# A change to a kernel

A Trainium2 kernel in raw Bass. Each change is traced through the code before it is run; then its result is given, and at the end why.

## The inputs

The reference program's inputs, by name, type and shape:

~~~text
x: float32 [2, 2048, 512]
cond_2048: float32 [2, 1024]
mask_BxS_ik0: int32 [2, 2048]
L0_cond_norm_scale: float32 [512]
L0_cond_norm_bias: float32 [512]
L0_cond_Wq: float32 [512, 512]
L0_cond_bq: float32 [512]
L0_cond_Wk: float32 [512, 512]
L0_cond_bk: float32 [512]
L0_cond_Wv: float32 [512, 512]
L0_cond_bv: float32 [512]
L0_cond_film_emb_W: float32 [1024, 1024]
L0_cond_film_emb_b: float32 [1024]
L0_cond_film_norm_scale: float32 [512]
L0_cond_film_norm_bias: float32 [512]
L0_cond_film_out_W: float32 [512, 512]
L0_cond_film_out_b: float32 [512]
~~~

## The kernel

This version passes the check below. Parts that the changes do not touch are left out, as marked.

~~~python
import concourse.bass as bass
from concourse import mybir
from contextlib import ExitStack
F32 = mybir.dt.float32
F32R = mybir.dt.float32r
I32 = mybir.dt.int32
ALU = mybir.AluOpType
ACT = mybir.ActivationFunctionType
AX = mybir.AxisListType
P = 128
HEADS = 16
LN_EPS = 1e-5
NEG = -3.0e38
MAX_FLOOR = -1.0e38
def cond_block(nc, x, emb, mask, ns, nb, wq, bq, wk, bk, wv, bv, wf, bf, fs, fb, wo, bo, out):
    B, SEQ, D = x.shape
    E = emb.shape[1]
    TILES = SEQ // P
    C = D // P
    DH = D // HEADS
    HB = P // DH
    EC = E // P
    YC = DH + 1
    GW = HB * YC
    BANK = 512
    x_t = x.rearrange("b (p i) d -> b i p d", i=TILES)
    out_t = out.rearrange("b (p i) d -> b i p d", i=TILES)
    wf_t = wf.rearrange("(p c) n -> c p n", c=EC)
    with ExitStack() as ctx:
        def sb(name, shape, dt=F32):
            return ctx.enter_context(nc.sbuf_tensor(name, shape, dt))
        def sem(name):
            return ctx.enter_context(nc.semaphore(name))
        PS = ctx.enter_context(nc.psum_tensor("PS", [P, 8, BANK], F32))
        Wh = {w: sb(f"W{w}_high", [P, C, D], F32R) for w in "kqvo"}
        Wl = {w: sb(f"W{w}_low", [P, C, D], F32R) for w in "kqvo"}
        z32 = sb("z32", [P, TILES, D])
        k32 = sb("k32", [P, TILES, D])
        eq = sb("eq", [P, TILES, D])
        xs = sb("xs", [P, 2, D])
        zT_h = sb("zT_high", [P, 2, C, P], F32R)
        zT_l = sb("zT_low", [P, 2, C, P], F32R)
        ek_h = sb("ek_high", [P, 2, D], F32R)
        ek_l = sb("ek_low", [P, 2, D], F32R)
        z_h = sb("z_high", [P, 2, D], F32R)
        z_l = sb("z_low", [P, 2, D], F32R)
# ... lines 47 to 62 stand in the diff
        VROWS = len(VECS) * C + C
        vec_c = sb("vec_c", [P, VROWS])
        ns_c, nb_c, bv_c, fs_c, fb_c = (vec_c[:, n * C:(n + 1) * C] for n in range(5))
        bf_c = vec_c[:, 5 * C:VROWS]
        cv_c = sb("cv_c", [P, C])
        emb_wide = sb("emb_zero", [P, EC, 1, B])
        mask_i = sb("mask_i", [P, B, TILES], I32)
        mneg = sb("mask_neg", [P, B, TILES])
        emb_s = sb("emb_s", [P, B, EC])
        emb_g = sb("emb_g", [P, EC, B])
        emb_hl = sb("emb_high_low", [P, EC, 4, B], F32R)
        emb_now = sb("emb_now", [P, 2, 4 * B], F32R)
# ... lines 75 to 91 stand in the diff
        yn = z32[:, 4:6, :]
        s32 = z32[:, 6:8, :]
        xb = z32[:, 8:10, :]
# ... lines 95 to 98 left out
        x_in = [sem("x_in_0"), sem("x_in_1")]
        w_in = {w: [sem(f"w{w}_in_{c}") for c in range(C if w in "kq" else 1)] for w in "kqvo"}
        bkq_in, vec_in, emb_in, mask_in, bo_in = (sem(n) for n in ("bkq_in", "vec_in", "emb_in", "mask_in", "bo_in"))
        wf_in = [sem("wf_in_0"), sem("wf_in_1")]
        wf_high, wf_low, emb_s1, embT_ready, film_mm, film_out = (
            sem(n) for n in ("wf_high", "wf_low", "emb_split", "emb_now_s", "film_mm", "film_out"))
        wv_scaled, wv_low = sem("wv_scaled"), sem("wv_low")
# ... lines 106 to 119 stand in the diff
        g_blk, den_done, rden_ready, gn_ready, gt_done, gth_ready, gtl_ready, at_done, r32_s, rh_s, r_ready = (
            sem(n) for n in ("g_blk", "den_done", "rden_ready", "gn_ready", "gt_done", "gth_ready", "gtl_ready",
                             "at_done", "r32_s", "rh_s", "r_ready"))
        te_done, eTh_ready, eTl_ready, y_done, rq_s, y_evac, mv2_ready, ve2_s, rstd2_ready, yn_ready = (
            sem(n) for n in ("te_done", "eTh_ready", "eTl_ready", "y_done", "rq_s", "y_evac", "mv2_ready",
                             "ve2_s", "rstd2_ready", "yn_ready"))
        ts_done, silu_ready, sh_ready, sl_ready, o_done, xb_ready, o_ready = (
            sem(n) for n in ("ts_done", "silu_ready", "sh_ready", "sl_ready", "o_done", "xb_ready", "o_ready"))
        def need(eng, s, value):
            if not isinstance(value, int) or value > 0:
                eng.wait_ge(s, value)
        def pipeline(eng, first, last, lo, hi, stages, extra={}):
            def step(s):
                if extra.get(s):
                    extra[s]()
                for offset, fn in stages:
                    if 0 <= s + offset < TILES:
                        fn(s + offset, (s + offset) % 2)
            for s in range(first, lo):
                step(s)
            with eng.Fori(lo // 2, hi // 2) as pair:
                for u in range(2):
                    for offset, fn in stages:
                        fn(pair * 2 + (u + offset), (u + offset) % 2)
# ... lines 144 to 149 stand in the diff
            def load_x(b, i, u):
                sp.dma_start(xs[:, u, :], x_t[b, i]).then_inc(x_in[u], 16)
            def load_w(w, src):
                src = src.rearrange("(c p) n -> p c n", p=P)
                if w in "kq":
                    for c in range(C):
                        sp.dma_start(w_raw[w][:, c, :], src[:, c, :]).then_inc(w_in[w][c], 16)
# ... lines 157 to 175 stand in the diff
                if b == 0:
                    for c in range(EC):
# ... lines 178 to 184 left out
                        sp.dma_start(z32[:, u, :], wf_t[c][:, 0:D]).then_inc(wf_in[u], 16)
                        sp.dma_start(k32[:, u, :], wf_t[c][:, D:2 * D]).then_inc(wf_in[u], 16)
                for i in range(2):
# ... lines 188 to 193 stand in the diff
                def reload(i, u):
                    sp.wait_ge(xb_ready, n0 + i - 1)
                    load_x(b, i, u)
# ... lines 197 to 201 left out
                        reload(pair * 2 + (u + 2), u)
                        store(pair * 2 + u, u)
# ... lines 204 to 210 stand in the diff
                sp.wait_ge(out_st[u], 16 * B * TILES // 2)
        @block.gpsimd
        def _(pool):
# ... lines 214 to 226 left out
            g.affine_select(out=same_head[:, :, :], in_=same_head[:, :, :], compare_op=ALU.is_ge, fill=0.0,
                            base=DH - 1, pattern=[[DH, HB], [0, DH]], channel_multiplier=-1).then_inc(head_s, 1)
            def w_low_parts(w, high):
                for c in range(C):
# ... lines 231 to 253 stand in the diff
                                    ALU.subtract).then_inc(zl_ready, 1)
                def sum_ek(i, u):
                    pool.wait_ge(ek_ready, n0 + i + 1)
# ... lines 257 to 262 stand in the diff
                z_low(1, 1)
                sum_ek(1, 1)
                with pool.Fori(1, TILES // 2) as pair:
# ... lines 266 to 268 left out
                def rstd_y(i, u):
                    pool.wait_ge(mv2_ready, n0 + i + 1)
                    g.tensor_tensor(mv[:, u, 1:2], mv[:, u, 1:2], eps_c[:, :], ALU.add).then_inc(ve2_s, 1)
                    pool.wait_ge(ve2_s, n0 + i + 1)
                    g.tensor_tensor(rstd[:, u:u + 1], mv[:, u, 1:2], half_pow[:, :], ALU.pow).then_inc(rstd2_ready, 1)
                def s_low(i, u):
                    pool.wait_ge(sh_ready, n0 + i + 1)
                    g.tensor_tensor(ek_l[:, u, :], s32[:, u, :], ek_h[:, u, :].bitcast(F32),
                                    ALU.subtract).then_inc(sl_ready, 1)
# ... lines 278 to 288 stand in the diff
            for n, vec in enumerate(VECS):
                rows = vec.shape[0] // P
                act.dma_start(vec_rows[n * C:n * C + rows, :], vec.rearrange("(c p) -> c p", p=P)).then_inc(vec_in, 16)
            act.dma_start(emb_s[:, :, :], emb.rearrange("b (p c) -> p b c", c=EC)).then_inc(emb_in, 16)
            act.dma_start(bkq_b["k"], bk.partition_broadcast(P)).then_inc(bkq_in, 16)
# ... lines 294 to 306 stand in the diff
                for c in range(C):
                    if w in "kq":
                        act.wait_ge(w_in[w][c], 16)
                        a.activation(Wh[w][:, c, :], w_raw[w][:, c, :], ACT.Copy,
                                     scale=ns_c[:, c:c + 1]).then_inc(w_high, 1)
                    else:
                        if w == "v":
                            act.wait_ge(wv_scaled, c + 1)
# ... lines 315 to 320 stand in the diff
                    act.wait_ge(t_done, n0 + i + 1)
                    need(act, q_done, n0 + i - 1)
                    a.activation(zT_h[:, u, :, :], PS[:, 4 + u, :].rearrange("p (c t) -> p c t", c=C),
                                 ACT.Copy).then_inc(zTh_ready, 1)
# ... lines 325 to 331 left out
                def eT_keep(i, u):
                    if isinstance(i, int):
                        act.wait_ge(te_done, n0 + i + 1)
                    a.activation(eq[:, i, :], PS[:, 6 + u, :], ACT.Copy).then_inc(te_kept, 1)
# ... lines 336 to 354 stand in the diff
                    z_keep(3, 1)
                def p1_step(i, u):
                    if not isinstance(i, int):
                        act.wait_ge(te_done, n0 + i - 1)
                    zT_high(i + 1, 1 - u)
                    exp_q(i - 1, 1 - u)
# ... lines 361 to 366 stand in the diff
                    if b == 0 and i == 4:
                        high_parts("o")
# ... lines 369 to 416 left out
                if b == 0:
                    act.wait_ge(film_mm, EC)
# ... lines 419 to 424 stand in the diff
                    act.wait_ge(o_ready, n0)
# ... lines 426 to 442 left out
                for j in range(C):
# ... lines 444 to 464 stand in the diff
                        act.wait_ge(film_ready, 2)
                    need(act, sl_ready, n0 + i - 1)
                    for c in range(C):
                        a.activation(s32[:, u, c * P:(c + 1) * P], PS[:, 6, c * P:(c + 1) * P], ACT.Silu,
                                     bias=filmB[:, c, b:b + 1], scale=filmA[:, c, b:b + 1]).then_inc(silu_ready, 1)
                def s_high(i, u):
# ... lines 471 to 500 stand in the diff
                    if w == "o":
                        v.tensor_tensor(Wl[w][:, c, :], w_raw[w][:, c, :], Wh[w][:, c, :].bitcast(F32),
                                        ALU.subtract).then_inc(w_low, 1)
                    else:
                        v.scalar_tensor_tensor(out=Wl[w][:, c, :], in0=w_raw[w][:, c, :], scalar=ns_c[:, c:c + 1],
                                               in1=Wh[w][:, c, :].bitcast(F32), op0=ALU.mult,
# ... lines 507 to 580 stand in the diff
                        zT_low(b, pair * 2 + (u + 1), 1 - u)
                        normalize(b, pair * 2 + (u + 2), u)
# ... lines 583 to 631 left out
                with dve.Fori(2 + (b == 0) * EC // 2, TILES // 2 - 1) as pair:
                    for u in range(2):
                        ek_split(pair * 2 + u, u)
# ... lines 635 to 640 stand in the diff
                    dve.wait_ge(gth_ready, C * b + j + 1)
                    v.tensor_tensor(z_l[:, j % 2, :], PS[:, 4 + (j + 1) % 2, :], z_h[:, j % 2, :].bitcast(F32),
# ... lines 643 to 666 left out
                if b == 0:
# ... lines 668 to 677 left out
                    v.scalar_tensor_tensor(out=filmB[:, :, :], in0=filmT_s[:, 0:C, :], scalar=1.0,
                                           in1=fb_c.unsqueeze(2).broadcast_to([P, C, B]), op0=ALU.add,
                                           op1=ALU.mult).then_inc(film_out, 1)
# ... lines 681 to 694 stand in the diff
                    v.reciprocal(rq[:, u, :].rearrange("p (k h) -> p k h", k=2), y_ps[:, :, :, DH]).then_inc(rq_s, 1)
                    dve.wait_ge(rq_s, n0 + i + 1)
                    need(dve, ts_done, n0 + i - 1)
                    v.tensor_tensor(y32[:, u, :].rearrange("p (k h e) -> p k h e", k=2, e=DH), y_ps[:, :, :, 0:DH],
                                    rq[:, u, :].rearrange("p (k h) -> p k h", k=2).unsqueeze(3)
                                    .broadcast_to([P, 2, HEADS // 2, DH]), ALU.mult).then_inc(y_evac, 1)
                    dve.wait_ge(y_evac, n0 + i + 1)
                    v.bn_stats(bst[:, u, :], y32[:, u, :])
                    dve.drain()
                    v.bn_aggr(mv[:, u, :], bst[:, u, :]).then_inc(mv2_ready, 1)
                def y_norm(i, u):
                    dve.wait_ge(rstd2_ready, n0 + i + 1)
                    v.tensor_scalar(yn[:, u, :], y32[:, u, :], mv[:, u, 0:1], rstd[:, u:u + 1], ALU.subtract,
                                    ALU.mult).then_inc(yn_ready, 1)
                def result(i, u):
                    dve.wait_ge(o_done, n0 + i + 1)
                    dve.wait_ge(xb_ready, n0 + i + 1)
# ... lines 712 to 719 stand in the diff
                nc.tensor.matmul(out_ps, lh, rh, start=start, stop=False)
                nc.tensor.matmul(out_ps, lh, rl, start=False, stop=False)
                return nc.tensor.matmul(out_ps, ll, rh, start=False, stop=stop)
            def transposes(bank, src):
# ... lines 724 to 739 stand in the diff
            transpose_z(0, 0, 0)
            for b in range(B):
                n0 = b * TILES
                def project_k(i, u):
                    pe.wait_ge(zTl_ready, n0 + i + 1)
                    need(pe, k_evac, n0 + i - 1)
                    for c in range(C):
                        last = three(PS[:, u, :], zT_h[:, u, c, :], zT_l[:, u, c, :], Wh["k"][:, c, :],
                                     Wl["k"][:, c, :], c == 0, c == C - 1)
# ... lines 749 to 759 stand in the diff
                    pe.wait_ge(eq_ready, n0 + i + 1)
# ... lines 761 to 768 stand in the diff
                            pe.wait_ge(zTl_ready, 1)
# ... lines 770 to 794 stand in the diff
                    project_q(1, 1)
                    pe.wait_ge(o_ready, n0)
                    pe.wait_ge(silu_ready, C * n0)
                def p1_step(i, u):
                    transpose_z(b, i + 1, 1 - u)
                    transpose_e(i - 2, u)
# ... lines 801 to 806 stand in the diff
                        p1_step(pair * 2 + u, u)
# ... lines 808 to 820 left out
                def gram(i, u, first=False, final=False):
                    pe.wait_ge(ekl_ready, n0 + i + 1)
                    pe.wait_ge(zl_ready, n0 + i + 1)
# ... lines 824 to 830 stand in the diff
                            last.then_inc(g_blk, 1)
                        if final and j == 1:
                            sum_rows()
                    last.then_inc(g_done, 1)
                def sum_rows():
# ... lines 836 to 842 stand in the diff
                    pe.wait_ge(wf_low, c + 1)
# ... lines 844 to 919 left out
                def project_out(i, u):
# ... lines 921 to 924 left out
                    for c in range(C):
                        cols = slice(c * P, (c + 1) * P)
# ... lines 927 to 934 stand in the diff
def kernel(**inputs):
# ... lines 936 to 948 left out
~~~

## The check

Each version is built for the chip and then run in the instruction-level simulator with its race detector on. The run must end, and the outputs must be finite and agree with the reference within bounds. A version can fail by a data race, a semaphore race, a deadlock, NaN or inf, wrong values, a read of memory that it has not written, or a refusal by the build. The simulator fills memory that was never written with NaN and refuses most reads of bytes that still belong to an earlier tile.

## Change 1, to the kernel above

~~~diff
--- before.py
+++ after.py
@@ -47,16 +47,15 @@
         R32 = sb("attnT32", [P, C, HB, YC])
         R_h = sb("attnT_high", [P, C, HB, YC], F32R)
         R_l = sb("attnT_low", [P, C, HB, YC], F32R)
-        cq_hl = sb("cq_high_low", [P, D], F32R)
-        spread = sb("spread", [P, P], F32R)
         colbuf = sb("colbuf", [P, D])
         ck_b = sb("ck_rows", [P, D])
+        cq_b = sb("cq_rows", [P, D])
         es = sb("exp_q", [P, D])
         M_b = PS[:, 5, :]
         bo_b = sb("bo_rows", [P, D])
         ident = sb("ident", [P, P])
         same_head = sb("same_head", [P, HB, DH])
-        ones = sb("ones", [P, 1])
+        ones = sb("ones", [P, P])
         half_pow = sb("half_pow", [P, 1])
         eps_c = sb("eps_c", [P, 1])
         VECS = (ns, nb, bv, fs, fb, bf)
@@ -75,17 +74,16 @@
         filmT_s = sb("film_cols", [P, 2 * C, B])
         filmA = sb("filmA", [P, C, B])
         filmB = sb("filmB", [P, C, B])
-        bst = sb("bn_parts", [P, 2, 6])
-        mv = sb("mean_var", [P, 2, 2])
-        rstd = sb("rstd", [P, 2])
+        bst = sb("bn_parts", [P, 4, 6])
+        mv = sb("mean_var", [P, 4, 2])
+        rstd = sb("rstd", [P, 4])
         qm = sb("q_max", [P, 2, HEADS])
         mcol = sb("k_max_col", [P, C])
         rden = sb("rden", [P, C])
         rq = sb("rq", [P, 2, HEADS])
         w_raw = {"k": k32[:, 8:12, :], "q": k32[:, 12:16, :], "v": eq[:, 8:12, :], "o": eq[:, 12:16, :]}
         bkq_b = {"k": z32[:, 8, :], "q": z32[:, 9, :]}
-        cq_b = z32[:, 10, :]
-        nbB = z32[:, 11, :].rearrange("p (c t) -> p c t", c=C)
+        nbW = {"k": z32[:, 4:8, :], "q": eq[:, 4:8, :], "v": k32[:, 4:8, :]}
         vec_rows = z32[0:VROWS, 12, 0:P]
         film = z32[0:2 * B, 12:14, :]
         y32 = z32[:, 2:4, :]
@@ -106,14 +104,16 @@
         out_st = [sem("out_st_0"), sem("out_st_1")]
         consts, pow_s, ident_s, head_s = sem("consts"), sem("pow_s"), sem("ident_s"), sem("head_s")
         w_high, w_low = sem("w_high"), sem("w_low")
-        vecT, vec_ready, nbB_s, cps_done, ckq_s, cv_s = sem("vecT"), sem("vec_ready"), sem("nb_wide_s"), sem("c_ps_done"), sem("ckq_s"), sem("cv_s")
+        vecT, vec_ready, nbW_s, nbsum_s, cps_done, ckq_s, cv_s = (
+            sem(n) for n in ("vecT", "vec_ready", "nb_times_w", "nb_sum", "c_ps_done", "ckq_s", "cv_s"))
+        next_in = [sem("next_x_in_0"), sem("next_x_in_1")]
         mneg_s, emb_ready, film_row, filmT, film_ready = (
             sem(n) for n in ("mneg_s", "emb_ready", "film_row", "filmT", "film_ready"))
         mv_ready, ve_s, rstd_ready, z_ready, z_kept, te_kept = (
             sem(n) for n in ("mv_ready", "ve_s", "rstd_ready", "z_ready", "z_kept", "te_kept"))
         t_done, zTh_ready, zTl_ready = sem("t_done"), sem("zTh_ready"), sem("zTl_ready")
-        k_done, k_evac, kmax_s, q_done, qmax_s, qsub_s, eq_ready = (
-            sem(n) for n in ("k_done", "k_evac", "kmax_s", "q_done", "qmax_s", "qsub_s", "eq_ready"))
+        k_done, k_evac, kmax_s, q_done, q_evac, qmax_s, qsub_s, eq_ready = (
+            sem(n) for n in ("k_done", "k_evac", "kmax_s", "q_done", "q_evac", "qmax_s", "qsub_s", "eq_ready"))
         mt1, mcol_s, mbig_s, mt2 = (sem(n) for n in ("mt1", "mcol_s", "mbig_s", "mt2"))
         ks_ready, ek_ready, ekh_s, ekl_ready, zh_ready, zl_ready, acc_s, g_done = (
             sem(n) for n in ("ks_ready", "ek_ready", "ekh_s", "ekl_ready", "zh_ready", "zl_ready", "acc_s", "g_done"))
@@ -144,6 +144,11 @@
             for s in range(hi, last):
                 step(s)
         P4_STEPS = (-3, TILES + 1, 4, TILES - 4)
+        LOADS = TILES - 1
+        def x_arrived(eng, b, i, u, p4):
+            eng.wait_ge(x_in[u], 16 * (b * LOADS + p4 * TILES // 2 + 1) + 8 * (i - u))
+        def z_at(b, i, u):
+            return z32[:, i, :] if b and isinstance(i, int) and i < 2 else xs[:, u, :]
         block = ctx.enter_context(nc.Block())
         @block.sync
         def _(sp):
@@ -157,19 +162,20 @@
                 else:
                     sp.dma_start(w_raw[w], src).then_inc(w_in[w][0], 16)
             load_x(0, 0, 0)
+            load_x(0, 1, 1)
             load_w("k", wk)
-            load_x(0, 1, 1)
             load_w("q", wq)
             load_w("v", wv)
             load_w("o", wo)
             for b in range(B):
                 n0 = b * TILES
                 def load_p1(i, u):
-                    need(sp, t_done, n0 + i - 1)
-                    need(sp, z_kept, n0 + i - 1)
+                    sp.wait_ge(t_done, n0 + i - 1)
+                    sp.wait_ge(z_kept, n0 + i - 1)
                     load_x(b, i, u)
-                for i in range(2, 4):
-                    load_p1(i, i % 2)
+                if b == 0:
+                    for i in range(2, 4):
+                        load_p1(i, i % 2)
                 with sp.Fori(2, TILES // 2) as pair:
                     for u in range(2):
                         load_p1(pair * 2 + u, u)
@@ -188,6 +194,13 @@
                     sp.wait_ge(t_done, n0 + TILES)
                     sp.wait_ge(z_kept, n0 + TILES)
                     load_x(b, i, i)
+                if b + 1 < B:
+                    sp.wait_ge(zh_ready, n0 + TILES)
+                    sp.wait_ge(zl_ready, n0 + TILES)
+                    if b == 0:
+                        sp.wait_ge(wf_low, EC)
+                    for i in range(2):
+                        sp.dma_start(z32[:, i, :], x_t[b + 1, i]).then_inc(next_in[i], 16)
                 def store(i, u):
                     sp.wait_ge(o_ready, n0 + i + 1)
                     sp.dma_start(out_t[b, i], ob[:, u, :]).then_inc(out_st[u], 16)
@@ -204,7 +217,7 @@
                 if b + 1 < B:
                     for i in range(2):
                         sp.wait_ge(xb_ready, n0 + TILES - 1 + i)
-                        load_x(b + 1, i, i)
+                        load_x(b + 1, 2 + i, i)
                 for i in range(TILES - 2, TILES):
                     store(i, i % 2)
             for u in range(2):
@@ -231,23 +244,46 @@
                     pool.wait_ge(w_high, high + c + 1)
                     g.tensor_tensor(Wl[w][:, c, :], w_raw[w][:, c, :], Wh[w][:, c, :].bitcast(F32),
                                     ALU.subtract).then_inc(wv_low, 1)
+            def nb_sum(n, w):
+                for c in range(1, C):
+                    pool.wait_ge(nbW_s, n * C + c + 1)
+                    if c > 1:
+                        pool.wait_ge(nbsum_s, n * (C - 1) + c - 1)
+                    g.tensor_tensor(nbW[w][:, 0, :], nbW[w][:, 0, :], nbW[w][:, c, :], ALU.add).then_inc(nbsum_s, 1)
             for b in range(B):
                 n0 = b * TILES
-                def rstd_p1(i, u):
+                def rstd_x(i, slot):
                     pool.wait_ge(mv_ready, n0 + i + 1)
-                    g.tensor_tensor(mv[:, u, 1:2], mv[:, u, 1:2], eps_c[:, :], ALU.add).then_inc(ve_s, 1)
+                    g.tensor_tensor(mv[:, slot, 1:2], mv[:, slot, 1:2], eps_c[:, :], ALU.add).then_inc(ve_s, 1)
                     pool.wait_ge(ve_s, n0 + i + 1)
-                    g.tensor_tensor(rstd[:, u:u + 1], mv[:, u, 1:2], half_pow[:, :], ALU.pow).then_inc(rstd_ready, 1)
-                for i in range(6):
-                    rstd_p1(i, i % 2)
-                if b == 0:
-                    w_low_parts("v", 2 * C)
-                    rstd_p1(6, 0)
-                    w_low_parts("o", 3 * C)
-                    rstd_p1(7, 1)
-                with pool.Fori(3 + (b == 0), TILES // 2) as pair:
+                    g.tensor_tensor(rstd[:, slot:slot + 1], mv[:, slot, 1:2], half_pow[:, :],
+                                    ALU.pow).then_inc(rstd_ready, 1)
+                def q_shift(i, u):
+                    pool.wait_ge(qmax_s, n0 + i + 1)
+                    q3 = eq[:, i, :].rearrange("p (h d) -> p h d", d=DH)
+                    g.tensor_tensor(q3, q3, qm[:, u, :].unsqueeze(2).broadcast_to([P, HEADS, DH]),
+                                    ALU.subtract).then_inc(qsub_s, 1)
+                if b == 0:
+                    rstd_x(0, 0)
+                    rstd_x(1, 1)
+                    nb_sum(0, "k")
+                    nb_sum(1, "q")
+                rstd_x(2, 0)
+                q_shift(0, 0)
+                rstd_x(3, 1)
+                if b == 0:
+                    nb_sum(2, "v")
+                q_shift(1, 1)
+                for i in range(2, 6):
+                    rstd_x(i + 2, i % 2)
+                    if b == 0 and i >= 4:
+                        w_low_parts("vo"[i - 4], (i - 2) * C)
+                    q_shift(i, i % 2)
+                with pool.Fori(3, TILES // 2 - 1) as pair:
                     for u in range(2):
-                        rstd_p1(pair * 2 + u, u)
+                        rstd_x(pair * 2 + (u + 2), u)
+                        q_shift(pair * 2 + u, u)
+                q_shift(TILES - 2, 0)
                 def z_low(i, u):
                     pool.wait_ge(zh_ready, n0 + i + 1)
                     g.tensor_tensor(z_l[:, u, :], z32[:, i, :], z_h[:, u, :].bitcast(F32),
@@ -257,6 +293,7 @@
                     need(pool, acc_s, n0 + i)
                     g.tensor_tensor(colbuf[:, :], colbuf[:, :], k32[:, i, :], ALU.add).then_inc(acc_s, 1)
                 z_low(0, 0)
+                q_shift(TILES - 1, 1)
                 pool.wait_ge(mt2, b + 1)
                 pool.wait_ge(ek_ready, n0 + 1)
                 g.tensor_copy(colbuf[:, :], k32[:, 0, :]).then_inc(acc_s, 1)
@@ -278,11 +315,21 @@
                 def residual(i, u):
                     if isinstance(i, int) and i == 0:
                         pool.wait_ge(bo_in, 16)
-                    pool.wait_ge(x_in[u], 16 * (b * TILES + TILES // 2 + 1) + 8 * (i - u))
+                    x_arrived(pool, b, i, u, True)
                     need(pool, o_ready, n0 + i - 1)
                     g.tensor_tensor(xb[:, u, :], xs[:, u, :], bo_b[:, :], ALU.add).then_inc(xb_ready, 1)
                 pool.wait_ge(gt_done, C * (b + 1))
-                pipeline(pool, *P4_STEPS, [(2, rstd_y), (1, s_low), (1, residual)])
+                pipeline(pool, -3, TILES - 3, *P4_STEPS[2:], [(2, rstd_y), (1, s_low), (1, residual)])
+                more = b + 1 < B
+                residual(TILES - 2, 0)
+                if more:
+                    rstd_x(TILES, 2)
+                rstd_y(TILES - 1, 1)
+                s_low(TILES - 2, 0)
+                residual(TILES - 1, 1)
+                if more:
+                    rstd_x(TILES + 1, 3)
+                s_low(TILES - 1, 1)
         @block.scalar
         def _(act):
             a = nc.scalar
@@ -294,13 +341,10 @@
             act.dma_start(bkq_b["q"], bq.partition_broadcast(P)).then_inc(bkq_in, 16)
             act.dma_start(mask_i[:, :, :], mask.rearrange("b (p i) -> p b i", i=TILES)).then_inc(mask_in, 16)
             act.dma_start(bo_b[:, :], bo.partition_broadcast(P)).then_inc(bo_in, 16)
-            act.wait_ge(emb_in, 16)
-            for b in range(B):
-                a.activation(emb_g[:, :, b], emb_s[:, b, :], ACT.Silu).then_inc(emb_ready, 1)
             def high_parts(w):
                 act.wait_ge(vec_ready, 1)
                 if w == "v":
-                    act.wait_ge(cv_s, 1)
+                    act.wait_ge(nbW_s, 3 * C)
                     for c in range(C):
                         a.activation(w_raw[w][:, c, :], w_raw[w][:, c, :], ACT.Copy,
                                      scale=ns_c[:, c:c + 1]).then_inc(wv_scaled, 1)
@@ -315,6 +359,12 @@
                         else:
                             act.wait_ge(w_in[w][0], 16)
                         a.activation(Wh[w][:, c, :], w_raw[w][:, c, :], ACT.Copy).then_inc(w_high, 1)
+            def nb_times(w):
+                for c in range(C):
+                    if w == "v" and c == 0:
+                        act.wait_ge(w_in[w][0], 16)
+                    a.activation(nbW[w][:, c, :], w_raw[w][:, c, :], ACT.Copy,
+                                 scale=nb_c[:, c:c + 1]).then_inc(nbW_s, 1)
             for b in range(B):
                 n0 = b * TILES
                 def zT_high(i, u):
@@ -336,19 +386,22 @@
                 if b == 0:
                     zT_high(0, 0)
                     high_parts("k")
+                    nb_times("k")
+                    high_parts("q")
+                    zT_high(1, 1)
                     z_keep(0, 0)
-                    high_parts("q")
+                    nb_times("q")
                     z_keep(1, 1)
-                    zT_high(1, 1)
                     z_keep(2, 0)
                     zT_high(2, 0)
+                    nb_times("v")
+                    act.wait_ge(emb_in, 16)
+                    for batch in range(B):
+                        a.activation(emb_g[:, :, batch], emb_s[:, batch, :], ACT.Silu).then_inc(emb_ready, 1)
                     exp_q(0, 0)
                     z_keep(3, 1)
                 else:
-                    zT_high(1, 1)
-                    for u in range(2):
-                        act.wait_ge(out_st[u], 8 * n0)
-                    act.wait_ge(o_done, n0)
+                    act.wait_ge(yn_ready, n0)
                     z_keep(2, 0)
                     zT_high(2, 0)
                     exp_q(0, 0)
@@ -361,6 +414,16 @@
                     eT_keep(i - 2, u)
                     z_keep(i + 2, u)
                 for i in range(2, 6):
+                    if b == 0 and i == 2:
+                        act.wait_ge(nbsum_s, C - 1)
+                        act.wait_ge(cps_done, 1)
+                    if b and i == 2:
+                        act.wait_ge(ts_done, n0)
+                    if b and i == 4:
+                        act.wait_ge(sl_ready, n0)
+                        act.wait_ge(o_ready, n0)
+                        for slot in range(2):
+                            act.wait_ge(out_st[slot], 8 * n0)
                     p1_step(i, i % 2)
                     if b == 0 and i == 3:
                         high_parts("v")
@@ -419,6 +482,15 @@
                     act.wait_ge(zl_ready, TILES - 2)
                     for half in range(2):
                         a.activation(film[:, half, :], PS[0:2 * B, 6 + half, :], ACT.Copy).then_inc(film_row, 1)
+                def eT_high(i, u):
+                    need(act, y_done, n0 + i - 1)
+                    a.activation(zT_h[:, u, :, :], eq[:, i, :].rearrange("p (c t) -> p c t", c=C),
+                                 ACT.Copy).then_inc(eTh_ready, 1)
+                act.wait_ge(q_done, n0 + TILES)
+                if b == 0:
+                    act.wait_ge(film_mm, EC)
+                for i in range(2):
+                    eT_high(i, i)
                 act.wait_ge(rden_ready, b + 1)
                 if b:
                     act.wait_ge(xb_ready, n0)
@@ -444,21 +516,14 @@
                     if j + 1 < C:
                         scale_g(j + 1)
                     gt_high(j)
-                def eT_high(i, u):
-                    need(act, y_done, n0 + i - 1)
-                    if isinstance(i, int) and i < 2:
-                        act.wait_ge(q_done, n0 + TILES)
-                    a.activation(zT_h[:, u, :, :], eq[:, i, :].rearrange("p (c t) -> p c t", c=C),
-                                 ACT.Copy).then_inc(eTh_ready, 1)
-                def next_zT():
-                    act.wait_ge(z_ready, n0 + TILES + 1)
-                    a.activation(z32[:, 0, :], xs[:, 0, :], ACT.Copy).then_inc(z_kept, 1)
-                    act.wait_ge(t_done, n0 + TILES + 1)
-                    act.wait_ge(y_done, n0 + TILES)
-                    a.activation(zT_h[:, 0, :, :], PS[:, 4, :].rearrange("p (c t) -> p c t", c=C),
-                                 ACT.Copy).then_inc(zTh_ready, 1)
-                    act.wait_ge(z_ready, n0 + TILES + 2)
-                    a.activation(z32[:, 1, :], xs[:, 1, :], ACT.Copy).then_inc(z_kept, 1)
+                def next_zT(i):
+                    act.wait_ge(t_done, n0 + TILES + i + 1)
+                    act.wait_ge(y_done, n0 + TILES - 1 + i)
+                    for half, signal in enumerate((z_kept, zTh_ready)):
+                        cols = slice(half * C // 2, (half + 1) * C // 2)
+                        a.activation(zT_h[:, i, cols, :],
+                                     PS[:, 4 + i, half * D // 2:(half + 1) * D // 2].rearrange("p (c t) -> p c t", t=P),
+                                     ACT.Copy).then_inc(signal, 1)
                 def silu(i, u):
                     act.wait_ge(ts_done, n0 + i + 1)
                     if isinstance(i, int) and i == 0:
@@ -471,30 +536,47 @@
                     act.wait_ge(silu_ready, (i + n0 + 1) * C)
                     need(act, o_done, n0 + i - 1)
                     a.activation(ek_h[:, u, :], s32[:, u, :], ACT.Copy).then_inc(sh_ready, 1)
-                pipeline(act, *P4_STEPS, [(3, eT_high), (1, silu), (1, s_high)],
-                         {TILES - 1: b + 1 < B and next_zT})
+                pipeline(act, -1, *P4_STEPS[1:], [(3, eT_high), (1, silu), (1, s_high)],
+                         {TILES - 2: b + 1 < B and (lambda: next_zT(0)),
+                          TILES - 1: b + 1 < B and (lambda: next_zT(1))})
         @block.vector
         def _(dve):
             v = nc.vector
             v.memset(ones[:, :], 1.0).then_inc(consts, 1)
             v.memset(R32[:, :, :, :], 0.0).then_inc(r32_s, 1)
-            v.memset(nbB[:, :, :], 1.0 / 64).then_inc(nbB_s, 1)
-            dve.wait_ge(nbB_s, 1)
-            v.tensor_copy(spread[:, :], nbB[:, 0, :]).then_inc(nbB_s, 1)
-            dve.wait_ge(nbB_s, 2)
+            def first_of_next(b, i):
+                return b > 0 and isinstance(i, int) and i < 2
             def stats(b, i, u):
-                dve.wait_ge(x_in[u], 16 * (b * TILES + 1) + 8 * (i - u))
-                v.bn_stats(bst[:, u, :], xs[:, u, :])
+                slot = u
+                if first_of_next(b, i):
+                    dve.wait_ge(next_in[i], 16 * b)
+                    slot = 2 + i
+                else:
+                    x_arrived(dve, b, i, u, False)
+                v.bn_stats(bst[:, slot, :], z_at(b, i, u))
                 dve.drain()
-                v.bn_aggr(mv[:, u, :], bst[:, u, :]).then_inc(mv_ready, 1)
+                v.bn_aggr(mv[:, slot, :], bst[:, slot, :]).then_inc(mv_ready, 1)
             def normalize(b, i, u):
+                slot = 2 + i if first_of_next(b, i) else u
                 dve.wait_ge(rstd_ready, b * TILES + i + 1)
-                v.tensor_scalar(xs[:, u, :], xs[:, u, :], mv[:, u, 0:1], rstd[:, u:u + 1], ALU.subtract,
-                                ALU.mult).then_inc(z_ready, 1)
+                v.tensor_scalar(z_at(b, i, u), z_at(b, i, u), mv[:, slot, 0:1], rstd[:, slot:slot + 1],
+                                ALU.subtract, ALU.mult).then_inc(z_ready, 1)
             def zT_low(b, i, u):
                 dve.wait_ge(zTh_ready, b * TILES + i + 1)
                 v.tensor_tensor(zT_l[:, u, :, :], PS[:, 4 + u, :].rearrange("p (c t) -> p c t", c=C),
                                 zT_h[:, u, :, :].bitcast(F32), ALU.subtract).then_inc(zTl_ready, 1)
+            def k_out(b, i, u):
+                dve.wait_ge(k_done, b * TILES + i + 1)
+                v.scalar_tensor_tensor(out=k32[:, i, :], in0=PS[:, u, :], scalar=mneg[:, b, bass.ds(i, 1)],
+                                       in1=ck_b[:, :], op0=ALU.add, op1=ALU.add).then_inc(k_evac, 1)
+                dve.wait_ge(k_evac, b * TILES + i + 1)
+                if isinstance(i, int) and i == 0:
+                    if b:
+                        dve.wait_ge(den_done, b)
+                    v.tensor_copy(colbuf[:, :], k32[:, 0, :]).then_inc(kmax_s, 1)
+                else:
+                    dve.wait_ge(kmax_s, b * TILES + i)
+                    v.tensor_tensor(colbuf[:, :], colbuf[:, :], k32[:, i, :], ALU.max).then_inc(kmax_s, 1)
             def low_parts(w, at):
                 for c in range(C):
                     dve.wait_ge(w_high, C * at + c + 1)
@@ -507,74 +589,63 @@
                                                op1=ALU.subtract).then_inc(w_low, 1)
             stats(0, 0, 0)
             normalize(0, 0, 0)
+            stats(0, 1, 1)
+            normalize(0, 1, 1)
             dve.wait_ge(vecT, 1)
             v.tensor_copy(vec_c[:, :], PS[:, 7, 0:VROWS]).then_inc(vec_ready, 1)
             dve.wait_ge(vec_ready, 1)
-            for c in range(C):
-                v.tensor_copy(nbB[:, c, :], nb_c[:, c:c + 1].broadcast_to([P, P])).then_inc(nbB_s, 1)
-            dve.wait_ge(mask_in, 16)
-            v.tensor_scalar(mneg[:, :, :], mask_i[:, :, :], 1.0, NEG, ALU.is_equal, ALU.mult).then_inc(mneg_s, 1)
             zT_low(0, 0, 0)
             low_parts("k", 0)
-            stats(0, 1, 1)
-            normalize(0, 1, 1)
             low_parts("q", 1)
-            dve.wait_ge(bkq_in, 32)
-            dve.wait_ge(cps_done, 1)
-            v.tensor_tensor(ck_b[:, :], PS[:, 6, :], bkq_b["k"], ALU.add).then_inc(ckq_s, 1)
-            dve.wait_ge(cps_done, 2)
-            v.tensor_tensor(cq_b, PS[:, 7, :], bkq_b["q"], ALU.add).then_inc(ckq_s, 1)
-            dve.wait_ge(ckq_s, 2)
-            v.tensor_copy(cq_hl[:, :], cq_b).then_inc(ckq_s, 1)
-            dve.wait_ge(ckq_s, 3)
-            v.tensor_tensor(cq_hl[P // 2:P, :], z32[P // 2:P, 10, :], cq_hl[P // 2:P, :].bitcast(F32),
-                            ALU.subtract).then_inc(ckq_s, 1)
             for b in range(B):
                 n0 = b * TILES
-                def k_out(i, u):
-                    dve.wait_ge(k_done, n0 + i + 1)
-                    v.scalar_tensor_tensor(out=k32[:, i, :], in0=PS[:, u, :], scalar=mneg[:, b, bass.ds(i, 1)],
-                                           in1=ck_b[:, :], op0=ALU.add, op1=ALU.add).then_inc(k_evac, 1)
-                def k_max(i, u):
-                    dve.wait_ge(k_evac, n0 + i + 1)
-                    if isinstance(i, int) and i == 0:
-                        if b:
-                            dve.wait_ge(den_done, b)
-                        v.tensor_copy(colbuf[:, :], k32[:, 0, :]).then_inc(kmax_s, 1)
-                    else:
-                        dve.wait_ge(kmax_s, n0 + i)
-                        v.tensor_tensor(colbuf[:, :], colbuf[:, :], k32[:, i, :], ALU.max).then_inc(kmax_s, 1)
                 def q_out(i, u):
                     dve.wait_ge(q_done, n0 + i + 1)
-                    q_ps = PS[:, 2 + u, :].rearrange("p (h d) -> p h d", d=DH)
-                    v.tensor_reduce(qm[:, u, :], q_ps, axis=AX.X, op=ALU.max).then_inc(qmax_s, 1)
-                    dve.wait_ge(qmax_s, n0 + i + 1)
-                    v.tensor_tensor(eq[:, i, :].rearrange("p (h d) -> p h d", d=DH), q_ps,
-                                    qm[:, u, :].unsqueeze(2).broadcast_to([P, HEADS, DH]),
-                                    ALU.subtract).then_inc(qsub_s, 1)
+                    need(dve, qsub_s, n0 + i - 1)
+                    v.tensor_tensor(eq[:, i, :], PS[:, 2 + u, :], cq_b[:, :], ALU.add).then_inc(q_evac, 1)
+                    dve.drain()
+                    v.tensor_reduce(qm[:, u, :], eq[:, i, :].rearrange("p (h d) -> p h d", d=DH), axis=AX.X,
+                                    op=ALU.max).then_inc(qmax_s, 1)
                 def k_stage(i, u):
-                    k_out(i, u)
-                    k_max(i, u)
-                if b:
-                    zT_low(b, 0, 0)
+                    k_out(b, i, u)
+                if b == 0:
+                    dve.wait_ge(mask_in, 16)
+                    v.tensor_scalar(mneg[:, :, :], mask_i[:, :, :], 1.0, NEG, ALU.is_equal,
+                                    ALU.mult).then_inc(mneg_s, 1)
+                    stats(b, 2, 0)
+                    zT_low(b, 1, 1)
+                    normalize(b, 2, 0)
+                    dve.wait_ge(bkq_in, 32)
+                    dve.wait_ge(cps_done, 1)
+                    v.tensor_tensor(ck_b[:, :], PS[:, 6, :], bkq_b["k"], ALU.add).then_inc(ckq_s, 1)
+                    dve.wait_ge(ckq_s, 1)
+                    dve.wait_ge(mneg_s, 1)
+                    k_stage(0, 0)
+                    dve.wait_ge(cps_done, 2)
+                    v.tensor_tensor(cq_b[:, :], PS[:, 7, :], bkq_b["q"], ALU.add).then_inc(ckq_s, 1)
+                    dve.wait_ge(ckq_s, 2)
+                else:
+                    stats(b, 2, 0)
+                    normalize(b, 2, 0)
                     dve.wait_ge(eTl_ready, n0)
-                for i in range(2):
-                    stats(b, i + 2, i)
-                    zT_low(b, i + 1, 1 - i)
-                    normalize(b, i + 2, i)
-                    k_stage(i, i)
-                    q_out(i, i)
-                    if b == 0 and i == 0:
-                        dve.wait_ge(cv_s, 1)
-                        v.tensor_tensor(cv_c[:, :], PS[:, 7, 0:C], bv_c[:, :], ALU.add).then_inc(cv_s, 1)
-                        dve.wait_ge(emb_ready, B)
-                        v.memset(emb_wide[:, :, :, :], 0.0).then_inc(emb_s1, 1)
-                        v.tensor_copy(emb_hl[:, :, 0, :], emb_g[:, :, :]).then_inc(emb_s1, 1)
-                        dve.wait_ge(emb_s1, 2)
-                        v.tensor_tensor(emb_hl[:, :, 1, :], emb_g[:, :, :], emb_hl[:, :, 0, :].bitcast(F32),
-                                        ALU.subtract).then_inc(emb_s1, 1)
-                        v.tensor_copy(emb_hl[:, :, 2, :], emb_g[:, :, :]).then_inc(emb_s1, 1)
-                        v.tensor_copy(emb_hl[:, :, 3, :], emb_wide[:, :, 0, :]).then_inc(emb_s1, 1)
+                q_out(0, 0)
+                stats(b, 3, 1)
+                zT_low(b, 2, 0)
+                normalize(b, 3, 1)
+                k_stage(1, 1)
+                q_out(1, 1)
+                if b == 0:
+                    dve.wait_ge(cv_s, 1)
+                    v.tensor_tensor(cv_c[:, :], PS[:, 7, 0:C], bv_c[:, :], ALU.add).then_inc(cv_s, 1)
+                    dve.wait_ge(emb_ready, B)
+                    v.memset(emb_wide[:, :, :, :], 0.0).then_inc(emb_s1, 1)
+                    v.tensor_copy(emb_hl[:, :, 0, :], emb_g[:, :, :]).then_inc(emb_s1, 1)
+                    dve.wait_ge(emb_s1, 2)
+                    v.tensor_tensor(emb_hl[:, :, 1, :], emb_g[:, :, :], emb_hl[:, :, 0, :].bitcast(F32),
+                                    ALU.subtract).then_inc(emb_s1, 1)
+                    v.tensor_copy(emb_hl[:, :, 2, :], emb_g[:, :, :]).then_inc(emb_s1, 1)
+                    v.tensor_copy(emb_hl[:, :, 3, :], emb_wide[:, :, 0, :]).then_inc(emb_s1, 1)
+                    dve.wait_ge(nbsum_s, 3 * (C - 1))
                 with dve.Fori(1, TILES // 2 - 1) as pair:
                     for u in range(2):
                         stats(b, pair * 2 + (u + 2), u)
@@ -635,6 +706,12 @@
                         k_shift(pair * 2 + (u + 2), u)
                 ek_split(TILES - 2, 0)
                 ek_split(TILES - 1, 1)
+                def eT_low(i, u):
+                    dve.wait_ge(eTh_ready, n0 + i + 1)
+                    v.tensor_tensor(zT_l[:, u, :, :], eq[:, i, :].rearrange("p (c t) -> p c t", c=C),
+                                    zT_h[:, u, :, :].bitcast(F32), ALU.subtract).then_inc(eTl_ready, 1)
+                for i in range(2):
+                    eT_low(i, i)
                 dve.wait_ge(den_done, b + 1)
                 v.reciprocal(rden[:, :], PS[:, 4, 0:C]).then_inc(rden_ready, 1)
                 for j in range(C):
@@ -681,14 +758,9 @@
                     dve.wait_ge(film_out, 3)
                     v.tensor_tensor(filmB[:, :, :], filmB[:, :, :], filmT_s[:, C:2 * C, :],
                                     ALU.add).then_inc(film_ready, 1)
-                def eT_low(i, u):
-                    dve.wait_ge(eTh_ready, n0 + i + 1)
-                    v.tensor_tensor(zT_l[:, u, :, :], eq[:, i, :].rearrange("p (c t) -> p c t", c=C),
-                                    zT_h[:, u, :, :].bitcast(F32), ALU.subtract).then_inc(eTl_ready, 1)
-                def next_z():
-                    for i in range(2):
-                        stats(b + 1, i, i)
-                        normalize(b + 1, i, i)
+                def eT_low_from_2(i, u):
+                    if not isinstance(i, int) or i >= 2:
+                        eT_low(i, u)
                 def y_out(i, u):
                     dve.wait_ge(y_done, n0 + i + 1)
                     y_ps = y_bank(u).rearrange("p k (h e) -> p k h e", e=YC)
@@ -712,8 +784,26 @@
                     if not isinstance(i, int) or n0 + i >= 2:
                         dve.wait_ge(out_st[u], 8 * (n0 + i - u))
                     v.tensor_tensor(ob[:, u, :], PS[:, 5 + 2 * u, :], xb[:, u, :], ALU.add).then_inc(o_ready, 1)
-                pipeline(dve, *P4_STEPS, [(3, eT_low), (2, y_out), (-1, result), (2, y_norm)],
-                         {TILES - 1: b + 1 < B and next_z})
+                pipeline(dve, -2, TILES - 3, *P4_STEPS[2:], [(3, eT_low_from_2), (2, y_out), (-1, result), (2, y_norm)])
+                more = b + 1 < B
+                if more:
+                    stats(b + 1, 0, 0)
+                y_out(TILES - 1, 1)
+                result(TILES - 4, 0)
+                if more:
+                    normalize(b + 1, 0, 0)
+                y_norm(TILES - 1, 1)
+                if more:
+                    stats(b + 1, 1, 1)
+                    zT_low(b + 1, 0, 0)
+                result(TILES - 3, 1)
+                if more:
+                    normalize(b + 1, 1, 1)
+                result(TILES - 2, 0)
+                if more:
+                    k_out(b + 1, 0, 0)
+                    zT_low(b + 1, 1, 1)
+                result(TILES - 1, 1)
         @block.tensor
         def _(pe):
             def three(out_ps, lh, ll, rh, rl, start, stop):
@@ -724,16 +814,14 @@
                 for c in range(C):
                     last = nc.tensor.transpose(PS[:, bank, c * P:(c + 1) * P], src[:, c * P:(c + 1) * P], ident[:, :])
                 return last
-            def bias_rows(w, bank):
-                for c in range(C):
-                    pe.wait_ge(w_in[w][c], 16)
-                    last = nc.tensor.matmul(PS[:, bank, :], nbB[:, c, :], w_raw[w][:, c, :], start=(c == 0),
-                                            stop=(c == C - 1))
-                last.then_inc(cps_done, 1)
+            def bias_rows(n, w, bank):
+                pe.wait_ge(nbsum_s, (n + 1) * (C - 1))
+                nc.tensor.matmul(PS[:, bank, :], ones[:, :], nbW[w][:, 0, :], start=True,
+                                 stop=True).then_inc(cps_done, 1)
             def transpose_z(b, i, u):
                 pe.wait_ge(z_ready, b * TILES + i + 1)
                 need(pe, zTl_ready, b * TILES + i - 1)
-                transposes(4 + u, xs[:, u, :]).then_inc(t_done, 1)
+                transposes(4 + u, z_at(b, i, u)).then_inc(t_done, 1)
             pe.wait_ge(ident_s, 2)
             pe.wait_ge(vec_in, 16 * len(VECS))
             nc.tensor.transpose(PS[:, 7, 0:VROWS], vec_rows, ident[0:VROWS, 0:VROWS]).then_inc(vecT, 1)
@@ -749,11 +837,12 @@
                     last.then_inc(k_done, 1)
                 def project_q(i, u, part=slice(0, C)):
                     if part.start == 0:
-                        need(pe, qsub_s, n0 + i - 1)
-                        nc.tensor.matmul(PS[:, 2 + u, :], spread[:, :], cq_hl[:, :], start=True, stop=False)
+                        need(pe, q_evac, n0 + i - 1)
                     for c in range(part.start, part.stop):
+                        if b == 0 and isinstance(i, int) and i == 0:
+                            pe.wait_ge(w_low, C + c + 1)
                         last = three(PS[:, 2 + u, :], zT_h[:, u, c, :], zT_l[:, u, c, :], Wh["q"][:, c, :],
-                                     Wl["q"][:, c, :], False, c == C - 1)
+                                     Wl["q"][:, c, :], c == 0, c == C - 1)
                     if part.stop == C:
                         last.then_inc(q_done, 1)
                 def transpose_e(i, u):
@@ -761,8 +850,7 @@
                     need(pe, te_kept, n0 + i - 1)
                     transposes(6 + u, es[:, :]).then_inc(te_done, 1)
                 if b == 0:
-                    pe.wait_ge(nbB_s, 2 + C)
-                    bias_rows("k", 6)
+                    transpose_z(0, 1, 1)
                     for c in range(C):
                         pe.wait_ge(w_low, c + 1)
                         if c == 0:
@@ -770,25 +858,20 @@
                         last = three(PS[:, 0, :], zT_h[:, 0, c, :], zT_l[:, 0, c, :], Wh["k"][:, c, :],
                                      Wl["k"][:, c, :], c == 0, c == C - 1)
                     last.then_inc(k_done, 1)
-                    transpose_z(0, 1, 1)
-                    bias_rows("q", 7)
+                    project_q(0, 0)
+                    pe.wait_ge(consts, 1)
                     project_k(1, 1)
-                    pe.wait_ge(w_low, 2 * C)
-                    pe.wait_ge(ckq_s, 4)
-                    project_q(0, 0)
+                    bias_rows(0, "k", 6)
                     transpose_z(0, 2, 0)
-                    pe.wait_ge(w_in["v"][0], 16)
+                    bias_rows(1, "q", 7)
+                    project_q(1, 1)
+                    pe.wait_ge(nbsum_s, 3 * (C - 1))
+                    pe.wait_ge(ckq_s, 2)
                     for j in range(C):
-                        for c in range(C):
-                            last = nc.tensor.matmul(PS[:, 7, j:j + 1], w_raw["v"][:, c, j * P:(j + 1) * P],
-                                                    nb_c[:, c:c + 1], start=(c == 0), stop=(c == C - 1))
+                        last = nc.tensor.matmul(PS[:, 7, j:j + 1], nbW["v"][:, 0, j * P:(j + 1) * P],
+                                                ones[:, 0:1], start=True, stop=True)
                     last.then_inc(cv_s, 1)
-                    project_q(1, 1)
-                    pe.wait_ge(cv_s, 2)
                 else:
-                    pe.wait_ge(o_ready, n0 - 1)
-                    transpose_z(b, 1, 1)
-                    project_k(0, 0)
                     project_q(0, 0)
                     transpose_z(b, 2, 0)
                     project_k(1, 1)
@@ -801,6 +884,8 @@
                     project_k(i, u)
                     project_q(i, u)
                 for i in range(2, 4):
+                    if b == 0 and i == 3:
+                        pe.wait_ge(cv_s, 2)
                     p1_step(i, i % 2)
                 with pe.Fori(2, TILES // 2 - 1) as pair:
                     for u in range(2):
@@ -824,7 +909,7 @@
                     for j in range(C):
                         cols = slice(j * P, (j + 1) * P)
                         if first and j >= 2:
-                            pe.wait_ge(qsub_s, n0 + TILES - 3 + j)
+                            pe.wait_ge(q_evac, n0 + TILES - 3 + j)
                         last = three(PS[:, j, :], ek_h[:, u, cols], ek_l[:, u, cols], z_h[:, u, :], z_l[:, u, :],
                                      first, final)
                         if final and j < C - 1:
@@ -836,7 +921,7 @@
                     pe.wait_ge(acc_s, n0 + TILES)
                     pe.wait_ge(consts, 1)
                     for j in range(C):
-                        last = nc.tensor.matmul(PS[:, 4, j:j + 1], colbuf[:, j * P:(j + 1) * P], ones[:, :],
+                        last = nc.tensor.matmul(PS[:, 4, j:j + 1], colbuf[:, j * P:(j + 1) * P], ones[:, 0:1],
                                                 start=True, stop=True)
                     last.then_inc(den_done, 1)
                 def film_rows(c, u):
@@ -927,8 +1012,13 @@
                         last = three(PS[:, 5 + 2 * u, :], ek_h[:, u, cols], ek_l[:, u, cols], Wh["o"][:, c, :],
                                      Wl["o"][:, c, :], c == 0, c == C - 1)
                     last.then_inc(o_done, 1)
+                def next_k():
+                    project_k(TILES, 0)
+                    pe.wait_ge(o_ready, n0 + TILES - 1)
+                    transpose_z(b + 1, 1, 1)
                 pipeline(pe, *P4_STEPS, [(2, attend), (1, transpose_y), (0, project_out)],
-                         {TILES - 1: b + 1 < B and (lambda: transpose_z(b + 1, 0, 0))})
+                         {TILES - 2: b + 1 < B and (lambda: transpose_z(b + 1, 0, 0)),
+                          TILES - 1: b + 1 < B and next_k})
 _INS = ["x", "cond_2048", "mask_BxS_ik0", "L0_cond_norm_scale", "L0_cond_norm_bias", "L0_cond_Wq", "L0_cond_bq",
         "L0_cond_Wk", "L0_cond_bk", "L0_cond_Wv", "L0_cond_bv", "L0_cond_film_emb_W", "L0_cond_film_emb_b",
         "L0_cond_film_norm_scale", "L0_cond_film_norm_bias", "L0_cond_film_out_W", "L0_cond_film_out_b"]
~~~

### Trace

**Step 1. Hunks in order.**
- Buffers: `cq_hl` and `spread` leave, `cq_b` becomes its own tensor, `ones` is [P,P], `bst/mv/rstd` get 4 slots. `nbW` aliases z32 4:8, eq 4:8 and k32 4:8.
- Semaphores: `nbW_s`, `nbsum_s`, `next_in`, `q_evac` added; `nbB_s` removed.
- Helpers `x_arrived`, `z_at`.
- Sync: two first loads; for later batches tiles 0 and 1 go to z32[:,0:2], and tiles 2 and 3 are preloaded into xs.
- Pool: `nb_sum`, `q_shift`, unrolled phase-4 tail with `rstd_x`.
- Scalar: `nb_times`, split z32 waits, early `eT_high`, new `next_zT`.
- Vector: `q_out` evacuates to eq, early `eT_low`, unrolled tail with `k_out(b+1,0,0)`.
- Tensor: `bias_rows` from `ones`, `project_q` starts at c==0, `next_k`.

**Step 2. Load counts.** Batch 0 loads each xs slot TILES/2 times in phase 1 and TILES/2 in phase 4. Later batches load TILES/2-1 and TILES/2. Batch 1 tile 2 is load TILES+1 on slot 0; `x_arrived` gives 16*(TILES-1+1)+16 = 16*(TILES+1), a match. Batch 1 phase 4, tile 0: 16*(TILES-1+TILES/2+1) against load TILES+TILES/2, a match. Batch 2 tile 2 wants 2*LOADS+2 and gets it. `next_in[i]` reaches 16*(b+1) for batch b+1, and `stats` waits for 16 times that batch index.

**Step 3. Does the preload overwrite live z32?** Rows 0 and 1 are read by the high/low split and, in batch 0, hold film weights. The sync queue waits `zh_ready` and `zl_ready` at n0+TILES, and `wf_low` at EC. The xs preload of tiles 2 and 3 waits `xb_ready` n0+TILES-1+i, which is the residual that last read that slot.

**Step 4. nbW storage.** k: z32 4:8 is summed by Pool, read by the bias matmul, then overwritten by `z_keep(4)`; scalar waits `nbsum_s` C-1 and `cps_done` 1 at i==2. q: eq row 4 is first written by `q_out(4,...)`, after vector's wait on `cps_done` 2. v: k32 row 4 is written by `k_out` after `cv_s` 1 and `nbsum_s` 3*(C-1). `wv_scaled` overwrites the raw v weights only after `nbW_s` 3*C. Each Pool addition waits for the preceding sum and the next product. All overwrites are covered.

**Step 5. Bias arithmetic and operands.** The c-sum, then a ones matmul over partitions, gives nb times W on every row. `ones[:, :]` by [P,D] fp32 fills 512 columns, one bank. `cv` uses `ones[:, 0:1]` and the summed v rows. Removing the spread matmul leaves `c == 0` as the start flag, and `cq_b` is added at evacuation instead. Bank 7 goes from q bias to cv after `ckq_s` 2, and from cv to the transposed exp after `cv_s` 2 at i == 3.

**Step 6. Batch-0 start: any cycle?** Vector's normalize(2) needs Pool's `rstd_x(2)`, behind `nb_sum` k and q, which need scalar's `nb_times`. Scalar gets there with only `t_done` 2, `z_ready` and weight loads. Tensor's `project_k(1,1)` needs `zTl_ready` 2; vector reaches that after stats(2), whose load needs `z_kept` 1, issued before `nb_times("q")`. `bias_rows(0)` follows and releases `k_stage(0,0)`. `transpose_z(0,2,0)` needs normalize(2), already issued, so `cps_done` 2 follows. `nb_sum(2,"v")` needs `mv_ready` 4 first; vector's stats(3) does not wait on cv. No cycle.

**Step 7. Pool weights against shifts.** At i=4 Pool runs `rstd_x(6)`, then v low parts needing scalar's high v after p1_step(3). That step needs `exp_q(2)`, whose shift was issued at i=2. At i=5, the o parts follow p1_step(4), which needs shift 3 and normalize(6); both are ahead. The (i-2)*C offsets give 2C and 3C.

**Step 8. Query path.** `q_out` writes eq, drains, reduces and raises `qmax_s`; Pool's shift waits that. The drain sits between the eq write and the reduction that signals. qm slot reuse waits `qsub_s` n0+i-1, i.e. tile i-2. PSUM banks 2 and 3 are released by `q_evac`; gram waits TILES-1 for j=2 and TILES for j=3. All Pool operands are SBUF, so GpSimd's lack of PSUM access is respected.

**Step 9. z_low(0,0) before q_shift(TILES-1).** Would `zh_ready` come from a queue that first waits for the last shift? Its producer is in left-out lines; the printed lines show no cycle, and nothing is decided from the unseen ones.

**Step 10. Phase-4 tail coverage.** Vector's pipeline ends at s=TILES-4: y_out to TILES-2, result to TILES-5, y_norm to TILES-2. The hand-written tail supplies y_out and y_norm TILES-1 and results TILES-4 to TILES-1. Pool's tail supplies rstd_y TILES-1, and s_low and residual TILES-2 and TILES-1. Scalar starts at -1 with eT_high(2), since 0 and 1 ran earlier; vector skips those two through `eT_low_from_2`.

**Step 11. Tail ordering as a cycle test.** normalize(b+1,0) needs `rstd_x(TILES)`, behind residual(TILES-2), which needs `o_ready` n0+TILES-3: result(TILES-4), already ahead. Tensor then transposes next z at step TILES-2, scalar's `next_zT(0)` follows s_high(TILES-2), and vector's zT_low comes next. normalize(b+1,1) needs residual(TILES-1), needing result(TILES-3), ahead of it. `next_k` needs `o_ready` n0+TILES-1, result(TILES-2), whose projection was issued at step TILES-2. `k_out` needs only `project_k` before that wait. project_out(TILES-1) is last, after Pool's last s_low. The chain drains.

**Step 12. Tail memory.** `next_zT(0)` waits `y_done` n0+TILES-1 before zT_h slot 0; slot 1 waits n0+TILES. Bank 5 is reused after result(TILES-2). Slots 2 and 3 keep the new mv/rstd apart from y's. `k_out` into colbuf waits `den_done`. In the next batch, z_keep(2) waits `yn_ready`, z_keep(4) waits `ts_done`, and z_keep(6) waits `sl_ready`, `o_ready` and `out_st`.

**Step 13. Split zTh signal.** The first half of `next_zT` raises `z_kept`, the second `zTh_ready`; vector waits only the second. Is the first half ordered? Both are ACTIVATEs on one queue, and the Trainium skill describes ScalarE's queue as strict FIFO, though it does not spell out that completion of the second covers the first's writes. This stays a small doubt. The `z_kept` total still comes to TILES per batch.

**Step 14. Space.** Per partition, 2560 bytes leave (`cq_hl`, `spread`) and 2048+508+48+16+8 arrive: 68 bytes net.

**Step 15. Weighing.** No printed line gives a fault. The riskiest new access is the next batch's x load into z32[:,0:2], closed by `sp.wait_ge(zl_ready, n0 + TILES)` with its neighbours. Residual doubts are steps 9 and 13. The forecast is that the version will pass.

Verdict before the run: it passes the check (chance of passing: 73 in 100).

### Result

The version passed the check.

## Why change 1 passed

A near version deadlocked:

~~~text
DeadlockException: Deadlock detected!
simulate(): machine quiescent with 12 timeline(s) still parked — deadlock:
  Core 0: DVE waits for PL, PL waits for DVE.
  The program has branches, so an instruction said to be still to come may never run.
  Core 0: DVE is stuck at I-2349 (TensorScalarPtr, kernel.py:562): rstd_ready (Sem151) is 16 and must be >= 17. PL I-595 (TensorTensor, kernel.py:259) would add 1, but comes 2 instructions after I-591, where PL is stuck; 9 more instructions would add to it.
[cut]
~~~

From that version to this one:

~~~diff
--- before.py
+++ after.py
@@ -790,7 +790,7 @@
                     stats(b + 1, 0, 0)
                 y_out(TILES - 1, 1)
+                result(TILES - 4, 0)
                 if more:
                     normalize(b + 1, 0, 0)
-                result(TILES - 4, 0)
                 y_norm(TILES - 1, 1)
                 if more:
~~~

The riskiest place is vector's hand-written end of phase 4, where next-batch work is threaded between the last results. The deciding rule comes from the code: `normalize(b + 1, 0, 0)` waits for `rstd_ready`, which Pool raises in `rstd_x(TILES, 2)`. Pool runs that only after `residual(TILES - 2, 0)`, which has `need(pool, o_ready, n0 + i - 1)`.

The message's 17 equals `b*TILES+i+1` with b=1 and i=0, so TILES is 16. `residual(14, 0)` then needs `o_ready` 13 in batch 0, and the thirteenth increment comes from `result(12, 0)`, that is `result(TILES - 4, 0)`.

The near version put `normalize(b + 1, 0, 0)` ahead of that result on the same vector queue, so vector waited for Pool and Pool for vector. The message agrees: `rstd_ready` is 16 and must reach 17, and the Pool instruction that would raise it comes 2 instructions after I-591. The text is cut before it names I-591's wait; `o_ready` is the likely one.

In the passing version `result(TILES - 4, 0)` stands before `normalize(b + 1, 0, 0)`, so the count reaches 13 first. The second pair is ordered the same way: `residual(15, 1)` needs `o_ready` 14, and `result(TILES - 3, 1)` precedes `normalize(b + 1, 1, 1)`.

The trace in hindsight. The forecast was right, and step 11 decided it: "result(TILES-4), already ahead" is the order the near version lacks. Two steps use "only" too widely. Step 6 says scalar gets there "with only `t_done` 2, `z_ready` and weight loads"; `high_parts` also waits `vec_ready` 1, which vector raises earlier. Step 11 says `k_out` "needs only `project_k`"; its colbuf copy also waits `den_done`, met earlier, as step 12 itself notes. Neither alters a verdict. Step 10 says that vector "skips those two through `eT_low_from_2`"; vector's pipeline starts at -2, so with offset 3 it first reaches tile 1, and the guard skips tile 1 alone while tile 0 is never reached. The coverage it concludes still holds. The counts in steps 2, 8, 10 and 14 recompute correctly. Step 9 rested on left-out lines; the pass settles that no deadlock arises there in the simulator. Step 13's doubt drew no report in the simulator; the chip side is not run.

To carry over. When a pipelined tail is unrolled and next-batch work is inserted, follow each inserted wait through the other engine's queue, and check that every signal of the waiting engine that that queue needs first, directly or through other engines, is issued earlier on the waiting engine.
